# A change to a kernel

A Trainium2 kernel in raw Bass. Each change is traced through the code before it is run; then its result is given, and at the end why.

## The inputs

The reference program's inputs, by name, type and shape:

~~~text
x: float32 [3125, 128]
src: int32 [50000]
dst: int32 [50000]
edge_weight: float32 [50000]
L0_gnn_W: float32 [128, 128]
L0_gnn_a: float32 [256, 1]
L1_gnn_W: float32 [3, 128, 128]
L1_gnn_b: float32 [3, 128]
L2_gnn_W: float32 [5, 256, 256]
L2_gnn_w_ih: float32 [768, 256]
L2_gnn_w_hh: float32 [768, 256]
L2_gnn_b_ih: float32 [768]
L2_gnn_b_hh: float32 [768]
L2_gnn_l0_w: float32 [256, 384]
L2_gnn_l0_b: float32 [256]
L2_gnn_l1_w: float32 [128, 256]
L2_gnn_l1_b: float32 [128]
L3_gnn_W1: float32 [128, 128]
L3_gnn_b1: float32 [128]
L3_gnn_W2: float32 [128, 128]
L3_gnn_b2: float32 [128]
~~~

## The kernel

This version passes the check below. Parts that the changes do not touch are left out, as marked.

~~~python
import concourse.bass as bass
from concourse import mybir
from concourse.alu_op_type import AluOpType as ALU
from contextlib import ExitStack
N, D, E = 3125, 128, 50000
P = 125
T = N // P
CH = 500
NQ = CH // P
NC = N // CH
SC = NC + 1
LANE = 128
ROWS = (4, 4, 4, 4, 3, 3, 3)
FIRST = (0, 4, 8, 12, 16, 19, 22)
CHUNK = [c for c in range(SC) for _ in range(ROWS[c])]
ET = -(-E // LANE)
EG = 4
WIN = 512 // T
NW = -(-N // WIN)
WC = WIN * T
WH = -(-NW // LANE)
ROUND = 1.5 * 2.0 ** 23
S2 = 256
GL, CL = 5, 3
GATES = 3 * S2
# ... lines 26 to 29 left out
SPAN = 3
SB = SPAN * WH
PAD_SRC, PAD_DST = N + 1, -2
BATCH, RD, LEAD = 4, 3, 8
NBATCH = -(-ET // BATCH)
TILES = NBATCH * BATCH
# ... lines 36 to 39 left out
TABLE = ZF * LANE * ZW
# ... lines 41 to 44 left out
RP, RX = 3, 3
assert TABLE >= DUMP + LANE and TABLE >= (N + 3) * N and PAD_SRC * N < DUMP
f32, f16, bf16, i32 = mybir.dt.float32, mybir.dt.float16, mybir.dt.bfloat16, mybir.dt.int32
ACT = mybir.ActivationFunctionType
X = mybir.AxisListType.X
def gnn_kernel(nc, x, src, dst, ew, aW, aA, cW, cB, gW, wih, whh, bih, bhh, l0w, l0b, l1w, l1b,
               w1, b1, w2, b2, out):
    ctx = ExitStack()
    def dram(name, shape, dt=f32):
        return nc.dram_tensor(name, shape, dt).ap()
    WT = dram("WT", (TABLE, 1))
    sD = dram("sD", (1, N))
    digD = dram("digD", (EG * LANE, 8, LANE), f16)
    nearD = dram("nearD", (EG * LANE * LANE, 1))
    scatD = dram("scatD", (LANE, 2, TILES), i32)
    VD = dram("VD", (GL, LANE, 2 * GATES))
    whhD = dram("whhD", (LANE, 2 * GATES))
    l0D = dram("l0D", (LANE, 3 * 256))
    l1D = dram("l1D", (LANE, 2 * LANE))
    w12D = dram("w12D", (LANE, 2 * LANE))
    xhD = dram("xhD", (P, T, D))
    hnD = dram("hnD", (P, T, 2, S2), f16)
    hTD = dram("hTD", (128, 2, N))
    xhTD = dram("xhTD", (128, N))
    x1D = dram("x1D", (P, T, D))
    xh1D = dram("xh1D", (P, T, D))
    x2D = dram("x2D", (P, T, D))
    with ctx:
        def sem(name):
            return ctx.enter_context(nc.semaphore(name))
        banks = ctx.enter_context(nc.psum_tensor("banks", [128, 8, 512], f32))
        PS = [banks[:, i, :] for i in range(8)]
        big = ctx.enter_context(nc.sbuf_tensor("big", [128, T * N // 2 + 1], f32))
        A = big[:].bitcast(f16)[0:P, 0:T * N].rearrange("p (t n) -> p t n", n=N)
        def kept(name, shape, dt=f32):
            return ctx.enter_context(nc.sbuf_tensor(name, shape, dt))
        col = kept("cols", [P, 4, T])
# ... lines 82 to 89 stand in the diff
                ecol = sb("ecol", [128, 4, EG * LANE])
                edges = dict(
                    ecol=ecol,
                    comb=ecol[:, 0],
                    sib=ecol[:, 1],
                    keyc=ecol[:, 2],
                    wc=ecol[:, 3],
                    wp=sb("wp", [128, EG * LANE, 4], bf16),
                    rank=sb("rank", [128, 1], i32),
                    wcol=sb("wcol", [128, 2, SB * LANE]),
                    visits=sb("visits", [1, 4, 160], i32),
                    pairs=sb("pairs", [128, WC], f16),
                    nodes=sb("nodes", [128, P], f16),
                    first=sb("first", [128, NW]),
                    place=sb("place", [128, EG * LANE]),
                    past=sb("past", [128, NW]),
                    dump=sb("dump", [128, 1]),
                    rows=sb("rows", [8, RD, BATCH, 2, LANE], f16),
                    scol=col[:, 0, :],
                    trow=trow,
                    ident=ident,
                    identh=identh)
# ... lines 112 to 121 stand in the diff
    used = [0]
    def sb(name, shape, dt=f32):
        size, at = 1, used[0]
        for n in shape[1:]:
            size *= n
        used[0] += -(-size // (2 if dt == f16 else 1))
        assert used[0] <= T * N // 2, name
        v = big[0:shape[0], at:used[0]]
        if dt != f32:
            v = v.bitcast(dt)
        dims = " ".join(f"d{i}" for i in range(1, len(shape)))
        kw = {f"d{i}": shape[i] for i in range(2, len(shape))}
        return v[:, 0:size].rearrange(f"p ({dims}) -> p {dims}", **kw) if len(shape) > 2 else v[:, 0:size]
    return sb
def root(V_, done, y, v, tmp):
    done(V_.tensor_scalar(y.bitcast(i32), v.bitcast(i32), -0.5, float(0x5F3759DF), ALU.mult, ALU.add))
# ... lines 138 to 141 left out
def prepare(nc, sem, PS, big, edges, x, src, dst, ew, aW, aA, gW, wih, whh, l0w, l1w, w1, w2,
            digD, nearD, VD, whhD, l0D, l1D, w12D, xhD):
    with ExitStack() as c:
        sb = pieces(big)
        (ecol, wcol, wp, rank, visits, scol, trow, ident, identh, pairs, nodes, first, place, past, dump) = (edges[n] for n in (
            "ecol", "wcol", "wp", "rank", "visits", "scol", "trow", "ident", "identh", "pairs", "nodes", "first", "place", "past", "dump"))
# ... lines 148 to 182 left out
        xn = sb("xn", [P, T, D])
        h = sb("h", [P, T, D])
        hT = sb("hT", [128, N])
        stats = sb("stats", [P, T, 6])
# ... lines 187 to 205 left out
        loaded, a_in, w_in, g_in, rest_in, eloaded, ew_in, padded, made, chain = (
            sem(s) for s in ("loaded", "a_in", "w_in", "g_in", "rest_in", "eloaded", "ew_in", "padded", "made", "chain"))
        edge_t, edge_c, w_t, w_c, v_t, v_c, v_st = (
            sem(s) for s in ("edge_t", "edge_c", "w_t", "w_c", "v_t", "v_c", "v_st"))
        x_in, u_t, u_c, red_r, outs, cs_out, gathered, found, row_t, row_c, gath_t, gath_c, h_r, ht_t, ht_c, tr_t, tr_c = (
            sem(s) for s in ("x_in", "u_t", "u_c", "red_r", "outs", "cs_out", "gathered", "found", "row_t", "row_c", "gath_t", "gath_c",
                             "h_r", "ht_t", "ht_c", "tr_t", "tr_c"))
        dve_did = sem("dve_did")
        EDGES, CS, ABC, CAND, UPPER, TILES_, ROWS, REP, SCALED, DIGITS, LESS = range(1, 12)
        MADE, ALL = 7, 17
        def runs(nat, rows, cols, tr, per=4):
# ... lines 217 to 240 left out
        XA, xt = 13, x.rearrange("(k p) d -> p k d", p=P)
        assert VSTEPS <= LATE + SC - 1
        with nc.Block() as block:
# ... lines 244 to 313 left out
            def _(pe):
# ... lines 315 to 329 left out
                def feature_row(ch):
# ... lines 331 to 336 left out
                    nc.tensor.matmul(PS[(0, 5)[ch % 2]][0:P + 1, 0:w], ub[:], hT[:, ch * CH:ch * CH + w], start=True, stop=True).then_inc(tr_t, 1)
                pe.wait_ge(made, MADE)
                pe.wait_ge(loaded, 16)
# ... lines 340 to 356 left out
                pe.wait_ge(edge_c, EG)
# ... lines 358 to 376 left out
                for b in range(SPAN):
                    if b >= 2:
                        pe.wait_ge(gath_c, b - 1)
                    for q in range(2):
                        for hf in range(WH):
                            a = (q * WH + hf) * LANE
                            last = nc.tensor.transpose(PS[6 + b % 2][:, a:a + LANE], gath[:, q, b, hf, :], ident[:])
                    last.then_inc(gath_t, 1)
                pe.wait_ge(gath_c, SPAN)
                for ch in range(SC):
# ... lines 387 to 389 left out
                    for q in range(wid(ch) // P):
                        last = nc.tensor.transpose(PS[6 + ch % 2][:, q * P:(q + 1) * P], h[:, ch * NQ + q, :], ident[0:P, 0:P])
# ... lines 392 to 395 left out
                        feature_row(ch - 1)
                feature_row(SC - 1)
            @block.scalar
            def _(act):
# ... lines 400 to 408 stand in the diff
                    nc.scalar.copy(tr[:, b, a * 128:(a + m) * 128], PS[i % 6][:, 0:m * 128]).then_inc(w_c, 1)
                def folded(i):
                    l, j = i // 4, i % 4
                    act.wait_ge(v_t, i + 1)
# ... lines 413 to 416 left out
                    if j == 3:
# ... lines 418 to 420 left out
                        act.dma_start(VD[l], V[:, l % 2, :]).then_inc(v_st, 16)
                def affine(ch):
                    for q in range(wid(ch) // P):
                        j = ch * NQ + q
                        last = nc.scalar.activation(h[:, j, :], xn[:, j, :], ACT.Relu, bias=st[:, 3, j:j + 1], scale=st[:, 2, j:j + 1])
                    last.then_inc(h_r, 1)
                def turned(ch):
                    act.wait_ge(ht_t, ch + 1)
                    nc.scalar.copy(hT[:, ch * CH:ch * CH + wid(ch)], PS[6 + ch % 2][:, 0:wid(ch)]).then_inc(ht_c, 1)
                weights(0)
                for g in range(EG):
                    act.wait_ge(edge_t, g + 1)
                    nc.scalar.copy(ecol[:, :, g * LANE:(g + 1) * LANE], PS[6 + g % 2][:].rearrange("p (a t) -> p a t", a=4)).then_inc(edge_c, 1)
# ... lines 434 to 459 left out
            def _(dve):
                n = [0]
                def done(ins):
                    n[0] += 1
                    ins.then_inc(chain, 1)
                    dve.wait_ge(chain, n[0])
# ... lines 466 to 468 left out
                V_.scalar_tensor_tensor(near1[:], ef[:, 1], float(N), ef[:, 0], ALU.mult, ALU.add).then_inc(dve_did, 1)
# ... lines 470 to 485 left out
                each = lambda a: a[:, :, None].to_broadcast([128, EG, NW])
                bases = base[:, None, :].to_broadcast([128, EG, NW])
# ... lines 488 to 493 left out
                for g in range(1, EG):
# ... lines 495 to 502 left out
                done(V_.tensor_scalar(tmp[:], tmp[:], -ROUND, None, ALU.add))
                V_.tensor_scalar(digit(2), cs[:, :, 1, :], -float(P // 2 + 1), None, ALU.add)
                V_.tensor_scalar(digit(4), tmp[:], -float(DIGIT // 2), None, ALU.add)
                done(V_.scalar_tensor_tensor(tmp[:], tmp[:], -float(DIGIT), ef[:, 1], ALU.mult, ALU.add))
# ... lines 507 to 517 stand in the diff
                done(V_.memset(rows4[:], 0.0))
                done(V_.tensor_scalar(flat[:, 0:NW], red[:, 0, :], -1.0, FAR, ALU.mult, ALU.add))
                done(V_.tensor_scalar(flat[:, 0:NW], flat[:, 0:NW], float(ET - 1), None, ALU.min))
                done(V_.tensor_scalar(flat[:, 2 * LANE:2 * LANE + NW], red[:, 1, :], -1.0, 0.0, ALU.add, ALU.max))
                done(V_.tensor_tensor(rows4[:], rows4[:], ident[:, None, :].to_broadcast([128, 4, LANE]), ALU.mult))
# ... lines 523 to 530 stand in the diff
                left = [a[:].rearrange("p g e -> p (g e)") for a in (near, part)]
                done(V_.tensor_copy(wp[:, :, 0], w))
                for q in range(2):
# ... lines 534 to 539 stand in the diff
                done(V_.tensor_tensor(edge4[:].rearrange("p (a h) e -> p a h e", a=2), edge4[:].rearrange("p (a h) e -> p a h e", a=2),
                                      low[:, None, :, None].to_broadcast([128, 2, WH, LANE]), ALU.subtract))
                done(V_.tensor_scalar(inside[:], edge4[:], 1.0, None, ALU.is_ge))
                done(V_.scalar_tensor_tensor(inside[:], edge4[:], float(WIN * N), inside[:], ALU.is_le, ALU.mult))
                done(V_.tensor_tensor(inside[:], inside[:], lanes[:], ALU.mult))
# ... lines 545 to 574 left out
                dve.wait_ge(gathered, 16 * SB)
# ... lines 576 to 585 left out
                V_.tensor_copy(vis[:, 1, :], PS[0][0:1, WH * LANE:WH * LANE + NW]).then_inc(row_c, 1)
# ... lines 587 to 600 left out
                def rows_of(lo, hi):
                    for ch in range(lo, hi):
                        dve.wait_ge(tr_t, ch + 1)
                        V_.tensor_copy(trow[:, ch * CH:ch * CH + wid(ch)], PS[(0, 5)[ch % 2]][0:P + 1, 0:wid(ch)]).then_inc(tr_c, 1)
                rows_of(0, SC)
def counts(nc, sem, PS, banks, A, edges, sD, digD, scatD, WT):
    with ExitStack() as c:
        def sb(name, shape, dt=f32):
            return c.enter_context(nc.sbuf_tensor(name, shape, dt))
        scol, trow, comb, sib, keyc, wc, wp, rank, wcol, visits, pairs, nodes, first, place, past, dump = (edges[n] for n in (
# ... lines 611 to 619 left out
        (oh_made, win_r, win_out, late_r, x_made, x_prod, x_added, gap_r, eq_r, eq_used, outs, chain, dve_did) = (sem("w_" + n) for n in names)
        d_in = [sem(f"w_d{i}") for i in range(RD)]
# ... lines 622 to 627 left out
        assert sum(len(v) for v in due.values()) == NBATCH and NBATCH * BATCH == TILES and TILES <= 512
        def rest(eng, window):
            end = eng.value_load(visits[0:1, 3, 0:1], min_val=1, max_val=NW - 1)
# ... lines 631 to 637 left out
        with nc.Block() as block:
# ... lines 639 to 656 left out
            def _(dve):
# ... lines 658 to 667 left out
                def done(ins):
                    n[0] += 1
                    ins.then_inc(chain, 1)
                    dve.wait_ge(chain, n[0])
# ... lines 672 to 678 left out
                V_.tensor_tensor(scat[:, 0, :], wc[:, 0:nt], keyc[:, 0:nt], ALU.add).then_inc(dve_did, 1)
                dve.wait_ge(win_out, NW)
                dve.wait_ge(win_r, NW)
# ... lines 682 to 699 left out
            def _(act):
                def same(b):
# ... lines 702 to 704 left out
                    nc.scalar.activation(eq[:, b % 2].rearrange("p t e -> p (t e)"), PS[2 + b % 2][:], ACT.Relu, bias=1.0, scale=2.0).then_inc(eq_r, 1)
                for w in range(NW):
                    act.wait_ge(win_r, w + 1)
                    nc.scalar.copy(A[:, :, cols(w)], PS[w % 2][0:P, 0:width(w)].rearrange("p (n a) -> p a n", a=T)).then_inc(win_out, 1)
# ... lines 709 to 711 left out
            def _(pe):
                def gap(b):
                    pe.wait_ge(d_in[b % RD], 32 * (b // RD) + 32)
# ... lines 715 to 741 left out
                def more(w, n):
                    v0, v1 = span(pe, w)
                    with pe.Fori(v0, v1) as v:
                        pe.wait_ge(x_made, v + 1)
                        nc.tensor.matmul(PS[0][0:P, 0:WC], ohs[:, 0, 0], ohp[:, 0, 0], start=True, stop=True).then_inc(x_prod, 1)
                rest(pe, more)
class Done:
    def __init__(self, eng, sem):
        self.eng, self.sem, self.n = eng, sem, 0
    def __call__(self, ins, start=None):
        self.n += 1
        ins.then_inc(self.sem, 1)
        self.eng.wait_ge(self.sem, self.n if start is None else start + self.n)
def scatter(nc, pool, sems, lists, scatD, WT, first, end):
    got, added = sems
    stage = (0, SPLIT).index(first)
    pool.dma_start(lists[:], scatD[:, :, first:end]).then_inc(got, 16)
    pool.wait_ge(got, 16 * stage + 16)
    for t in range(first, end):
        nc.gpsimd.indirect_dma_start(out=WT, out_offset=bass.IndirectOffsetOnAxis(ap=lists[:, 0, t - first:t - first + 1], axis=0),
# ... lines 762 to 768 stand in the diff
        zero = sb("zero0", [128, 1, ZN])
        z = sb("z", [P, 2 * NQ, CH])
        half = sb("half", [P, 2, CH])
        XB, TB, HB = RX * NQ * D, RP * CH, NQ * D
        work = sb("work", [128, XB + TB + 3 * HB])
        xh = work[0:P, 0:XB].rearrange("p (r k d) -> p r k d", r=RX, d=D)
        PT = work[0:P, XB:XB + TB].rearrange("p (r n) -> p r n", r=RP)
        hT = work[:, XB + TB:XB + TB + CH]
        e_, y, t = (work[0:P, XB + TB + i * HB:XB + TB + (i + 1) * HB].rearrange("p (k d) -> p k d", d=D) for i in range(3))
        junk = work[0:P, 0:N]
        W = sb("aWs", [128, D])
        mx = sb("mx", [P, 4, T])
        part = sb("part", [P, T, SC])
        den = sb("den", [P, T])
        stats = sb("stats", [P, NQ, 6])
        mv = sb("mv", [P, NQ, 2])
        rs = sb("rsa", [P, 4, NQ])
        far = sb("far", [P, 1])
        nhalf = sb("nhalf", [P, 1])
        oneh = sb("oneh", [P, 1], f16)
        neg = z[:].rearrange("p u n -> p (u n)").bitcast(f16)[:, 0:2 * N].rearrange("p (h n) -> p h n", h=2)
        names = ("made", "loaded", "neg_r", "mx_r", "deg_r", "al_r", "l_r", "e_r", "p_r", "tp_r", "ev_r",
                 "mm_r", "hT_r", "o_r", "y_r", "exp_r", "x_in", "x1_r", "x1_out", "var_r", "rs_r", "deg_c", "xh_r", "xh_out", "chain", "pchain", "zero_r", "zeros")
        (made, loaded, neg_r, mx_r, deg_r, al_r, l_r, e_r, p_r, tp_r, ev_r,
         mm_r, hT_r, o_r, y_r, exp_r, x_in, x1_r, x1_out, var_r, rs_r, deg_c, xh_r, xh_out, chain, pchain, zero_r, zeros) = (sem("a0_" + n) for n in names)
        xh_in = [sem(f"a0_xh{i}") for i in range(RX)]
        xt = x.rearrange("(k p) d -> p k d", p=P)
        rows = ROWS
        segs = [list(range(FIRST[g], FIRST[g] + ROWS[g])) for g in range(SC)]
        steps = [(ch, g) for ch in range(SC) for g in range(SC)]
        units, cells = {}, {}
        for s, (ch, g) in enumerate(steps):
# ... lines 801 to 804 left out
        unit_list, cell_list = list(units), list(cells)
# ... lines 806 to 815 left out
        def cols(g):
            return slice(FIRST[g] * P, (FIRST[g] + ROWS[g]) * P)
        with nc.Block() as block:
            @block.sync
            def _(sp):
                sp.dma_start(W[:], aW).then_inc(loaded, 16)
                def fetch(s):
                    g = steps[s][1]
                    if s >= RX:
                        sp.wait_ge(mm_r, cells_of(s - RX)[-1] + 1)
                    sp.dma_start(xh[:, s % RX, 0:len(segs[g]), :], xhD[:, segs[g][0]:segs[g][-1] + 1, :]).then_inc(xh_in[s % RX], 16)
                def residual(ch):
                    if ch:
                        sp.wait_ge(xh_r, ch)
                        sp.wait_ge(x1_out, 16 * ch)
                    sp.dma_start(t[:, 0:rows[ch], :], xt[:, FIRST[ch]:FIRST[ch] + rows[ch], :]).then_inc(x_in, 16)
                def stores(ch):
                    tiles = slice(FIRST[ch], FIRST[ch] + rows[ch])
                    sp.wait_ge(x1_r, ch + 1)
                    sp.dma_start(x1D[:, tiles, :], t[:, 0:rows[ch], :]).then_inc(x1_out, 16)
                def normed(ch):
                    tiles = slice(FIRST[ch], FIRST[ch] + rows[ch])
                    sp.wait_ge(xh_r, ch + 1)
                    sp.dma_start(xh1D[:, tiles, :], y[:, 0:rows[ch], :]).then_inc(xh_out, 16)
                def clear(i):
                    sp.dma_start(WT[i * (LANE * ZW):(i + 1) * (LANE * ZW), :].rearrange("(p a w) o -> p a (w o)", p=LANE, w=ZN),
                                 zero[:].to_broadcast([128, ZW // ZN, ZN])).then_inc(zeros, 16)
                sp.wait_ge(zero_r, 1)
# ... lines 844 to 846 left out
                for s, (ch, g) in enumerate(steps):
# ... lines 848 to 855 left out
                    if s % 2 and 18 + s // 2 < ZF:
                        clear(18 + s // 2)
                    if ch and g == 5:
                        stores(ch - 1)
# ... lines 860 to 869 stand in the diff
                nc.gpsimd.memset(zero[:], 0.0).then_inc(zero_r, 1)
                nc.gpsimd.memset(far[:], BIG).then_inc(made, 1)
                nc.gpsimd.memset(oneh[:], 1.0).then_inc(made, 1)
                g_ = nc.gpsimd
                dn = Done(pool, pchain)
                dn(g_.memset(nhalf[:], -0.5))
                def inverse_root(y_, v, tmp):
                    dn(g_.tensor_tensor(y_, v, nhalf[:].to_broadcast([P, v.shape[1]]), ALU.pow))
# ... lines 878 to 880 left out
                def factors(ch):
                    k = rows[ch]
                    v, y_, tmp, nb = (rs[:, i, 0:k] for i in range(4))
                    pool.wait_ge(var_r, ch + 1)
                    if ch:
                        pool.wait_ge(xh_r, ch)
# ... lines 887 to 890 left out
                    g_.tensor_tensor(nb, tmp, y_, ALU.mult).then_inc(rs_r, 1)
                for ch in range(SC):
                    if not ch:
                        pool.wait_ge(deg_c, 1)
# ... lines 895 to 899 left out
            def _(act):
                act.wait_ge(made, 2)
                def shrink(s):
                    g = steps[s][1]
                    if s >= 2:
                        act.wait_ge(l_r, units_to(s - 2))
                    nc.scalar.activation(half[:, s % 2, 0:len(segs[g]) * P], trow[:, cols(g)], ACT.Copy, scale=ALPHA).then_inc(al_r, 1)
                shrink(0)
                for a in range(T):
                    if a >= 2:
                        act.wait_ge(mx_r, a - 1)
                    nc.scalar.activation(neg[:, a % 2, :], A[:, a, :], ACT.Relu, scale=-BIG, bias=far[:]).then_inc(neg_r, 1)
                shrink(1)
                act.wait_ge(mx_r, T + 1)
                def expo(s, q):
                    ch, g = steps[s]
                    w = len(segs[g]) * P
                    act.wait_ge(l_r, units[s, q] + 1)
                    nc.scalar.activation(slot(s, q)[:, 0:w], slot(s, q)[:, 0:w], ACT.Exp,
                                         bias=mx[:, 2, FIRST[ch] + q:FIRST[ch] + q + 1]).then_inc(e_r, 1)
                def evac(e):
                    act.wait_ge(tp_r, e + 1)
                    if e >= RP:
                        act.wait_ge(mm_r, e - RP + 1)
                    nc.scalar.copy(PT[:, e % RP, 0:width(e)], bank(e)[0:P, 0:width(e)]).then_inc(ev_r, 1)
                def turned(ch):
                    act.wait_ge(mm_r, cells[ch, T - 1] + 1)
                    if ch:
                        act.wait_ge(x1_r, ch)
                    nc.scalar.copy(hT[:, 0:rows[ch] * P], PS[ch % 2][:, 0:rows[ch] * P]).then_inc(hT_r, 1)
                def smooth(ch):
                    act.wait_ge(y_r, ch + 1)
# ... lines 932 to 940 stand in the diff
                        expo(s, q)
                        if q == 0 and s and s + 1 < len(steps):
                            shrink(s + 1)
                        if q == 1 and s:
# ... lines 945 to 961 left out
            def _(pe):
# ... lines 963 to 968 left out
                pe.wait_ge(loaded, 16)
                def product(e):
                    ch, j = cell_list[e]
                    s = ch * SC + CHUNK[j]
                    pe.wait_ge(xh_in[s % RX], 16 * (s // RX) + 16)
                    if ch >= 2 and j == 0:
                        pe.wait_ge(hT_r, ch - 1)
                    pe.wait_ge(ev_r, e + 1)
                    nc.tensor.matmul(PS[ch % 2][:, 0:width(e)], xh[:, s % RX, j - FIRST[CHUNK[j]], :], PT[:, e % RP, 0:width(e)],
                                     start=(j == 0), stop=(j == T - 1)).then_inc(mm_r, 1)
                def outer(ch):
                    pe.wait_ge(hT_r, ch + 1)
                    if ch:
                        pe.wait_ge(y_r, ch)
                    for q in range(rows[ch]):
                        last = nc.tensor.matmul(PS[6][0:P, q * D:(q + 1) * D], hT[:, q * P:(q + 1) * P], W[:], start=True, stop=True)
                    last.then_inc(o_r, 1)
# ... lines 986 to 1003 left out
            def _(dve):
# ... lines 1005 to 1013 left out
                s_, top, lift, m = col[:, 0, :], mx[:, 0, :], mx[:, 1, :], mx[:, 2, :]
# ... lines 1015 to 1017 left out
                V_.scalar_tensor_tensor(m, s_, ALPHA, m, ALU.mult, ALU.subtract).then_inc(mx_r, 1)
                dn(V_.tensor_scalar(lift, s_, 1.0 - ALPHA, None, ALU.mult))
                dve.wait_ge(mx_r, T + 1)
                def logit(s, q):
# ... lines 1022 to 1027 left out
                    V_.scalar_tensor_tensor(slot(s, q)[:, 0:w], trow[:, cols(g)], lift[:, FIRST[ch] + q:FIRST[ch] + q + 1],
                                            half[:, s % 2, 0:w], ALU.add, ALU.max).then_inc(l_r, 1)
# ... lines 1030 to 1042 left out
                def scale(ch):
                    k = rows[ch]
                    dve.wait_ge(o_r, ch + 1)
                    if ch:
                        dve.wait_ge(xh_out, 16 * ch)
                    V_.tensor_tensor(y[:, 0:k, :], PS[6][0:P, 0:k * D].rearrange("p (k d) -> p k d", d=D),
                                     den[:, FIRST[ch]:FIRST[ch] + k][:, :, None].to_broadcast([P, k, D]), ALU.mult).then_inc(y_r, 1)
                def shape(ch):
                    k = rows[ch]
                    o, e, x_ = y[:, 0:k, :], e_[:, 0:k, :], t[:, 0:k, :]
                    dve.wait_ge(exp_r, ch + 1)
                    dve.wait_ge(x_in, 16 * ch + 16)
                    dn(V_.tensor_scalar(e, e, 1.0, -1.0, ALU.min, ALU.add))
                    dn(V_.scalar_tensor_tensor(x_, o, 0.0, x_, ALU.max, ALU.add))
                    V_.tensor_tensor(x_, x_, e, ALU.add).then_inc(x1_r, 1)
                    dve.wait_ge(x1_r, ch + 1)
                    for q in range(k):
                        V_.bn_stats(stats[:, q, :], t[:, q, :]).then_inc(chain, 1)
                        dn.n += 1
                    dve.wait_ge(chain, dn.n)
                    if ch:
                        dve.wait_ge(rs_r, ch)
                    for q in range(k):
                        last = V_.bn_aggr(mv[:, q, :], stats[:, q, :])
                    last.then_inc(var_r, 1)
                u = 0
                for s, (ch, g) in enumerate(steps):
# ... lines 1070 to 1074 left out
                    if ch:
                        if g == 1:
                            share(ch - 1)
                        if g == 3:
                            scale(ch - 1)
                        if g == 4:
                            shape(ch - 1)
                    if s == 2:
                        dve.wait_ge(deg_r, 1)
                        V_.tensor_scalar(col[:, 1, :], PS[7][0:P, 0:T], 1.0, None, ALU.add).then_inc(deg_c, 1)
                weigh(u - 1)
# ... lines 1086 to 1092 stand in the diff
        lists1 = sb("lists1", [128, 2, SPLIT], i32)
        words = feat[:].rearrange("p t a d -> p (t a d)")
        xr = words.bitcast(f32).rearrange("p (a t d) -> p a t d", a=2, t=T)[:, 0]
        x2 = words.bitcast(f32).rearrange("p (a t d) -> p a t d", a=2, t=T)[:, 1]
        pair, odd = (words.rearrange("p (a t h d) -> p a t h d", a=2, t=T, h=2)[:, i] for i in range(2))
        G = (sb("G1", [P, T, 2, D], f16)[:], odd)
        aT = sb("aT1", [128, CH])
        W = sb("cWs", [128, CL, D])
        bias = sb("cBs", [P, CL, D])
        y = sb("y1", [P, NQ, D])
        n = sb("n1", [P, NQ, D])
        h = sb("h1", [P, NQ, D])
        hs = sb("hs1", [128, 2, CH])
# ... lines 1106 to 1119 stand in the diff
        tiles_of = lambda s: slice(s % SC * NQ, s % SC * NQ + k_of(s))
        count = lambda s, second: s + 1 if s < B0 else B0 + 2 * (s - B0) + 1 + second
        with nc.Block() as block:
            @block.gpsimd
            def _(pool):
# ... lines 1125 to 1132 stand in the diff
                    sp.wait_ge(var_r, count(s, 1))
                    sp.dma_start(x2D[:, tiles_of(s), :], x2[:, tiles_of(s), :]).then_inc(x2_out, 16)
                def turned_out(s):
                    ch = s - B0
                    w = k_of(s) * P
                    sp.wait_ge(hs_r, ch + 1)
                    for to in (hTD[:, 0, ch * CH:ch * CH + w], xhTD[:, ch * CH:ch * CH + w]):
# ... lines 1140 to 1150 left out
            def _(pe):
                def outer(s):
                    k, l = k_of(s), s // SC
                    pe.wait_ge(aT_r, s + 1)
                    if s >= 2:
                        pe.wait_ge(y_r, s - 1)
                    for q in range(k):
                        last = nc.tensor.matmul(PS[2 + s % 2][0:P, q * D:(q + 1) * D], aT[:, q * P:(q + 1) * P], W[:, l, :], start=True, stop=True)
                    last.then_inc(o_r, 1)
                def turn(s):
                    ch = s - B0
                    pe.wait_ge(n_r, count(s, 1))
# ... lines 1163 to 1167 left out
                for s in range(S):
                    l, ch = divmod(s, SC)
                    w, g = k_of(s) * P, G[l % 2]
                    if s >= 2:
                        pe.wait_ge(aT_r, s - 1)
                    for j in range(T):
                        if not ch and j % NQ == 0:
                            pe.wait_ge(g_r, SC * l + j // NQ + 1)
# ... lines 1176 to 1178 left out
                        if j == 7 and s:
                            if s == 1:
                                pe.wait_ge(loaded, 32)
# ... lines 1182 to 1188 left out
                    last.then_inc(agg_r, 1)
# ... lines 1190 to 1194 left out
            def _(act):
                act.dma_start(W[:], cW.rearrange("l p d -> p l d")).then_inc(loaded, 16)
                act.dma_start(bias[:], cB.rearrange("(o l) d -> o l d", o=1).to_broadcast([P, CL, D])).then_inc(loaded, 16)
                def high(to, t):
                    nc.scalar.activation(to[:, t, 0, :], xr[:, t, :], ACT.Identity, scale=col[:, 3, t:t + 1]).then_inc(hi_r, 1)
# ... lines 1200 to 1203 left out
                def norm1(s):
                    act.wait_ge(nb_r, count(s, 0))
                    for q in range(k_of(s)):
                        last = nc.scalar.activation(n[:, q, :], y[:, q, :], ACT.Identity, bias=st[:, 0, 3, q:q + 1], scale=st[:, 0, 2, q:q + 1])
                    last.then_inc(n_r, 1)
                def norm2(s):
                    act.wait_ge(nb_r, count(s, 1))
# ... lines 1211 to 1213 left out
                    for q in range(k_of(s)):
                        last = nc.scalar.activation(h[:, q, :], x2[:, s % SC * NQ + q, :], ACT.Relu, bias=st[:, 1, 3, q:q + 1], scale=st[:, 1, 2, q:q + 1])
                    last.then_inc(n_r, 1)
                    act.wait_ge(n_r, count(s, 1))
                    nc.scalar.activation(pair[:, tiles_of(s), 0, :], h[:, 0:k_of(s), :], ACT.Copy, scale=UP).then_inc(hi_r, 1)
                def out(s):
                    ch = s - B0
                    act.wait_ge(tr_r, ch + 1)
                    if ch >= 2:
# ... lines 1223 to 1231 stand in the diff
                    l, ch = divmod(s, SC)
                    w = k_of(s) * P
                    act.wait_ge(agg_r, s + 1)
                    if s:
                        act.wait_ge(o_r, s)
                    nc.scalar.activation(aT[:, 0:w], PS[s % 2][:, 0:w], ACT.Copy, scale=1.0 / UP).then_inc(aT_r, 1)
                    act.wait_ge(y_r, s + 1)
                    nc.scalar.activation(y[:, 0:k_of(s), :], y[:, 0:k_of(s), :], ACT.Relu).then_inc(rl_r, 1)
                    if ch and l < CL - 1:
                        highs(s - 1)
                    if ch and l == CL - 1:
# ... lines 1243 to 1246 left out
                    if ch == SC - 1 and l < CL - 1:
# ... lines 1248 to 1253 left out
            def _(dve):
# ... lines 1255 to 1258 left out
                def lows(s):
                    l, ch = divmod(s, SC)
                    dve.wait_ge(hi_r, T + l * T + ch * NQ + k_of(s))
                    for q in range(k_of(s)):
                        last = low(G[(l + 1) % 2], ch * NQ + q)
                    last.then_inc(g_r, 1)
                def front(s):
                    k, l, ch = k_of(s), s // SC, s % SC
                    dve.wait_ge(o_r, s + 1)
                    if s:
                        dve.wait_ge(n_r, count(s - 1, 0))
# ... lines 1270 to 1272 left out
                    last.then_inc(y_r, 1)
                def spread(v, s, second):
                    for q in range(k_of(s)):
                        last = V_.bn_stats(stats[:, q, :], v[:, q, :])
                    dn(last)
                    for q in range(k_of(s)):
                        last = V_.bn_aggr(mv[:, second, q, :], stats[:, q, :])
                    dn(last)
                    V_.tensor_scalar(st[:, second, 0, 0:k_of(s)], mv[:, second, 0:k_of(s), 1], EPS, None, ALU.add).then_inc(var_r, 1)
                def scales(s, second):
                    k = k_of(s)
                    var, sd, inv, nb = (st[:, second, i, 0:k] for i in range(4))
                    dve.wait_ge(var_r, count(s, second))
                    root(V_, dn, inv, var, sd)
                    V_.scalar_tensor_tensor(nb, mv[:, second, 0:k, 0], -1.0, inv, ALU.mult, ALU.mult).then_inc(nb_r, 1)
                def total(s):
                    v = xr[:, tiles_of(s), :]
                    dve.wait_ge(n_r, count(s, 0))
                    V_.tensor_tensor(v, v, n[:, 0:k_of(s), :], ALU.add).then_inc(x_r, 1)
                    dve.wait_ge(x_r, s + 1)
                    if s >= B0:
# ... lines 1294 to 1296 left out
                        spread(u, s, 1)
                def pairs(s):
                    i = s - B0
                    dve.wait_ge(hi_r, T * CL + i + 1)
                    V_.scalar_tensor_tensor(pair[:, tiles_of(s), 1, :], h[:, 0:k_of(s), :], UP, pair[:, tiles_of(s), 0, :],
# ... lines 1302 to 1310 stand in the diff
                dve.wait_ge(loaded, 32)
                for s in range(S):
                    l, ch = divmod(s, SC)
                    front(s)
                    if ch:
                        total(s - 1)
                    dve.wait_ge(rl_r, s + 1)
                    spread(y, s, 0)
                    if ch and l < CL - 1:
                        lows(s - 1)
                    if ch and l == CL - 1:
                        scales(s - 1, 1)
                    scales(s, 0)
                    if ch and l == CL - 1:
                        pairs(s - 1)
                    if ch == SC - 1:
                        total(s)
                        if l < CL - 1:
# ... lines 1329 to 1332 left out
def recurrent(nc, sem, PS, bih, bhh, l0b, l1b, b1, b2, out, scat_sems, scatD, WT, VD, whhD, l0D, l1D, w12D, x2D, xhTD, hnD, hTD,
              big, A, ident, feat):
    with ExitStack() as c:
        def sb(name, shape, dt=f32):
            return c.enter_context(nc.sbuf_tensor(name, shape, dt))
        lists2 = sb("lists2", [128, 2, ET - SPLIT], i32)
        G = feat
# ... lines 1340 to 1350 left out
        (loaded, Ga_in, Gb_in, V_in, H_in, agg_r, aT_r, gate_r, curve_r, state_r, hn_out, tr_r, hi_r, lo_r, st_out, bs_r) = (sem("g_" + n) for n in names)
        rows = (4, 4, 4, 4, 3, 3, 3)
        first = (0, 4, 8, 12, 16, 19, 22)
# ... lines 1354 to 1362 left out
        r_r, z_r, n_r = (lambda m, i=i: 3 * m + i for i in range(1, 4))
        u1, u2, d_r, dz_r, hn_r = (lambda m, i=i: 5 * m + i for i in range(1, 6))
        RING, HR = 5, 3
        tb = pieces(big)
        L0, L1, W = tb("L0", [128, 3, 256]), tb("L1", [128, 2, 128]), tb("W3", [128, 2, D])
        bl0, bl1 = tb("bl0", [128, 2]), tb("bl1", [128, 1])
        bb, ones = tb("bb", [2, NQ, D]), tb("ones", [2, P])
        hT = tb("hT3", [128, HR, 2, CH])
# ... lines 1371 to 1374 left out
        xc = tb("xc3", [P, T, D])
        x3T = tb("x3T", [128, N])
        st = tb("st3", [P, 4, NQ])
        stats = tb("stats3", [P, NQ, 6])
# ... lines 1379 to 1385 left out
        (dense_in, x3_in, m0, a0, m1, a1, tr, x_r, chain, nb_r, xh_r, t2, t2c,
         agg, a_r, b_r, o_g, o_r, out0, out1, w_used, small, o1) = (sem("t_" + n) for n in names)
        w_in = [sem(f"t_w{i}") for i in range(RING)]
        h_in = [sem(f"t_h{i}") for i in range(HR)]
# ... lines 1390 to 1393 left out
        with nc.Block() as block:
# ... lines 1395 to 1716 left out
            def _(dve):
# ... lines 1718 to 1722 left out
                def low(l, ch, hf):
# ... lines 1724 to 1727 left out
                    if ch >= KEPT:
                        hi, to = (G[:, first[ch]:first[ch] + k, part, hf * 128:(hf + 1) * 128] for part in range(2))
                    else:
                        hi, to = stg[:, 0:k, 0, :], stg[:, 0:k, 1, :]
# ... lines 1732 to 1822 left out
~~~

## The check

Each version is built for the chip and then run in the instruction-level simulator with its race detector on. The run must end, and the outputs must be finite and agree with the reference within bounds. A version can fail by a data race, a semaphore race, a deadlock, NaN or inf, wrong values, a read of memory that it has not written, or a refusal by the build. The simulator fills memory that was never written with NaN and refuses most reads of bytes that still belong to an earlier tile. The race detector takes semaphore waits and drains, with what follows from them, as order. Queue order serves between TensorE's matmuls and transposes, except in the row-tile case below; on another engine it does not order a compute instruction's write after an earlier compute instruction's read, whatever the distance. It also counts as data races, when nothing orders them, two engines on one PSUM bank and 32-partition quadrant, reads included; two matmuls from different row tiles of one tiling mode into one bank and quadrant; and two Pool instructions in which different Q7 cores both read or both write the same 16 partitions, the cores being counted from each operand's start partition. A wait on an engine's compute instruction covers its earlier compute instructions. Most reads of SBUF or PSUM bytes last written under another tensor's name are refused, padding included.

## Change 1, to the kernel above

~~~diff
--- before.py
+++ after.py
@@ -82,8 +82,10 @@
         ident = kept("ident", [128, 128])
         identh = kept("identh", [128, 128], f16)
         scat_sems = [sem("scat_" + n) for n in ("got", "added")]
+        landed = [sem("early_" + n) for n in ("a", "b", "c", "d")]
         with ExitStack() as c0:
-            trow = c0.enter_context(nc.sbuf_tensor("trow", [P + 1, N], f32))
+            room = c0.enter_context(nc.sbuf_tensor("room", [P + 1, T * D], f32))
+            trow = room[:, 0:N]
             with ExitStack() as c:
                 def sb(name, shape, dt=f32):
                     return c.enter_context(nc.sbuf_tensor(name, shape, dt))
@@ -112,10 +114,11 @@
                 prepare(nc, sem, PS, big, edges, x, src, dst, ew, aW, aA, gW, wih, whh, l0w, l1w, w1, w2,
                         digD, nearD, VD, whhD, l0D, l1D, w12D, xhD)
                 counts(nc, sem, PS, banks, A, edges, sD, digD, scatD, WT)
-            attention(nc, sem, PS, x, aW, xhD, x1D, xh1D, A, trow[0:P], ident, identh, col, scat_sems, scatD, WT)
+            attention(nc, sem, PS, x, aW, xhD, x1D, xh1D, A, trow[0:P], ident, identh, col, scat_sems, scatD, WT,
+                      room[0:P, :].rearrange("p (t d) -> p t d", d=D), landed)
         with ExitStack() as c1:
             feat = c1.enter_context(nc.sbuf_tensor("feat", [P, T, 2, S2], f16))
-            convolutions(nc, sem, PS, cW, cB, scat_sems, scatD, WT, xh1D, x1D, x2D, hTD, xhTD, A, ident, identh, col, feat)
+            convolutions(nc, sem, PS, cW, cB, scat_sems, scatD, WT, x1D, x2D, hTD, xhTD, A, ident, identh, col, feat, landed)
             recurrent(nc, sem, PS, bih, bhh, l0b, l1b, b1, b2, out, scat_sems, scatD, WT, VD, whhD, l0D, l1D, w12D, x2D, xhTD, hnD, hTD,
                       big, A, ident, feat)
 def pieces(big):
@@ -400,9 +403,9 @@
                 loads(act, src, ei[:, 0], eloaded)
                 act.dma_start(aWN[:, 0, :], aW).then_inc(loaded, 16)
                 act.dma_start(acol[:], aA.rearrange("(h p) o -> p (h o)", p=128), allow_slow_non_contiguous=True).then_inc(a_in, 16)
+                act.dma_start(xn[:, XA:T], xt[:, XA:T]).then_inc(x_in, 16)
                 act.wait_ge(dve_did, EDGES)
                 act.dma_start(nearD.rearrange("(g t e) o -> t g (e o)", g=EG, t=LANE), near1[:]).then_inc(cs_out, 16)
-                act.dma_start(xn[:, XA:T], xt[:, XA:T]).then_inc(x_in, 16)
                 def weights(i):
                     nat, tr, b, a, m = jobs[i]
                     act.wait_ge(w_t, i + 1)
@@ -507,11 +510,6 @@
                 done(V_.tensor_scalar(digit(5), tmp[:], -float(DIGIT // 2), None, ALU.add))
                 done(V_.scalar_tensor_tensor(tmp[:], cs[:, :, 1, :], -1.0, ef[:, 0], ALU.mult, ALU.add))
                 V_.tensor_scalar(digit(3), tmp[:], 1.0 / P, 1.0 / P - T // 2, ALU.mult, ALU.add).then_inc(dve_did, 1)
-                def spread(lo, hi):
-                    for j in range(lo, hi):
-                        V_.bn_stats(stats[:, j, :], xn[:, j, :])
-                dve.wait_ge(x_in, 32)
-                spread(0, 5)
                 dve.wait_ge(red_r, 1)
                 V_.memset(nil[:], 0.0)
                 flat = rows4[:].rearrange("p a e -> p (a e)")
@@ -523,8 +521,6 @@
                 done(V_.tensor_reduce(tl[:], rows4[:], X, ALU.add))
                 V_.tensor_copy(tli[:], tl[:]).then_inc(dve_did, 1)
                 done(V_.tensor_scalar(tl[:], tl[:], float(LANE), None, ALU.mult))
-                spread(5, T - 1)
-                done(V_.bn_stats(stats[:, T - 1, :], xn[:, T - 1, :]))
                 dve.wait_ge(edge_c, EG)
                 w = ecol[:, 3]
                 V_.tensor_copy(wp[:, :, 3], rank[:].bitcast(f32).to_broadcast([128, EG * LANE]))
@@ -534,6 +530,10 @@
                     done(V_.tensor_tensor(left[q], w, wp[:, :, q], ALU.subtract))
                     w = left[q]
                     done(V_.tensor_copy(wp[:, :, q + 1], w))
+                dve.wait_ge(x_in, 32)
+                for j in range(T):
+                    last = V_.bn_stats(stats[:, j, :], xn[:, j, :])
+                done(last)
                 dve.wait_ge(made, ALL)
                 done(V_.tensor_scalar(low[:], low[:], float(WIN * N), -1.0, ALU.mult, ALU.add))
                 dve.wait_ge(found, 64)
@@ -762,7 +762,8 @@
                                      in_=lists[:, 1, t - first:t - first + 1].bitcast(f32), in_offset=None,
                                      compute_op=ALU.add).then_inc(added, 16)
         pool.wait_ge(added, 16 * (t + 1))
-def attention(nc, sem, PS, x, aW, xhD, x1D, xh1D, A, trow, ident, identh, col, scat_sems, scatD, WT):
+GROUPS = ((0, 0, 2 * NQ), (1, 2 * NQ, 4 * NQ), (2, 4 * NQ, FIRST[SC - 1]))
+def attention(nc, sem, PS, x, aW, xhD, x1D, xh1D, A, trow, ident, identh, col, scat_sems, scatD, WT, early, landed):
     with ExitStack() as c:
         def sb(name, shape, dt=f32):
             return c.enter_context(nc.sbuf_tensor(name, shape, dt))
@@ -860,10 +861,12 @@
                     if ch and g == 6:
                         normed(ch - 1)
                         residual(ch)
+                sp.wait_ge(l_r, len(unit_list))
+                for s_, lo, hi in GROUPS:
+                    sp.wait_ge(xh_out, 16 * (CHUNK[hi - 1] + 1))
+                    sp.dma_start(early[:, lo:hi, :], xh1D[:, lo:hi, :]).then_inc(landed[s_], 16)
                 stores(SC - 1)
-                normed(SC - 1)
                 sp.wait_ge(x1_out, 16 * SC)
-                sp.wait_ge(xh_out, 16 * SC)
                 sp.wait_ge(zeros, 16 * ZF)
             @block.gpsimd
             def _(pool):
@@ -932,9 +935,11 @@
                     nc.scalar.activation(e_[:, 0:rows[ch], :], y[:, 0:rows[ch], :], ACT.Exp).then_inc(exp_r, 1)
                 def affine(ch):
                     act.wait_ge(rs_r, ch + 1)
+                    end = ch == SC - 1
                     for q in range(rows[ch]):
-                        last = nc.scalar.activation(y[:, q, :], t[:, q, :], ACT.Relu, bias=rs[:, 3, q:q + 1], scale=rs[:, 1, q:q + 1])
-                    last.then_inc(xh_r, 1)
+                        last = nc.scalar.activation(early[:, FIRST[ch] + q, :] if end else y[:, q, :], t[:, q, :], ACT.Relu,
+                                                    bias=rs[:, 3, q:q + 1], scale=rs[:, 1, q:q + 1])
+                    last.then_inc(landed[3] if end else xh_r, 1)
                 late = []
                 for s, (ch, g) in enumerate(steps):
                     for q in range(rows[ch]):
@@ -1086,7 +1091,7 @@
                 share(SC - 1)
                 scale(SC - 1)
                 shape(SC - 1)
-def convolutions(nc, sem, PS, cW, cB, scat_sems, scatD, WT, xh1D, x1D, x2D, hTD, xhTD, A, ident, identh, col, feat):
+def convolutions(nc, sem, PS, cW, cB, scat_sems, scatD, WT, x1D, x2D, hTD, xhTD, A, ident, identh, col, feat, landed):
     with ExitStack() as c:
         def sb(name, shape, dt=f32):
             return c.enter_context(nc.sbuf_tensor(name, shape, dt))
@@ -1106,14 +1111,12 @@
         stats = sb("stats1", [P, NQ, 6])
         mv = sb("mv1", [P, 2, NQ, 2])
         st = sb("st1", [P, 2, 4, NQ])
-        names = ("loaded", "xa", "xb", "xc", "hi_r", "g_r", "agg_r", "aT_r", "o_r", "y_r", "rl_r", "var_r", "nb_r", "n_r",
+        names = ("loaded", "hi_r", "g_r", "agg_r", "aT_r", "o_r", "y_r", "rl_r", "var_r", "nb_r", "n_r",
                  "x_r", "chain", "x1_in", "x2_out", "pair_r", "tr_r", "hs_r", "hs_out0", "hs_out1")
-        (loaded, xa, xb, xc, hi_r, g_r, agg_r, aT_r, o_r, y_r, rl_r, var_r, nb_r, n_r,
+        (loaded, hi_r, g_r, agg_r, aT_r, o_r, y_r, rl_r, var_r, nb_r, n_r,
          x_r, chain, x1_in, x2_out, pair_r, tr_r, hs_r, hs_out0, hs_out1) = (sem("c_" + i) for i in names)
         hs_out = (hs_out0, hs_out1)
-        x_in = (xa, xb, xb, xc, xc, xc, xc)
-        groups = ((xa, 0, NQ), (xb, NQ, 3 * NQ), (xc, 3 * NQ, T))
-        assert CL == 3 and SC == len(x_in)
+        assert CL == 3
         S, B0 = CL * SC, (CL - 1) * SC
         rows = [min(NQ, T - ch * NQ) for ch in range(SC)]
         k_of = lambda s: rows[s % SC]
@@ -1125,8 +1128,6 @@
                 scatter(nc, pool, scat_sems, lists1, scatD, WT, 0, SPLIT)
             @block.sync
             def _(sp):
-                for s_, lo, hi in groups:
-                    sp.dma_start(xr[:, lo:hi], xh1D[:, lo:hi]).then_inc(s_, 16)
                 sp.wait_ge(agg_r, B0)
                 sp.dma_start(x2, x1D).then_inc(x1_in, 16)
                 def rows_out(s):
@@ -1223,9 +1224,11 @@
                         act.wait_ge(hs_out[ch % 2], 32 * (ch // 2))
                     nc.scalar.copy(hs[:, ch % 2, 0:k_of(s) * P], PS[4 + ch % 2][:, 0:k_of(s) * P]).then_inc(hs_r, 1)
                 for ch in range(SC):
-                    for s_, lo, hi in groups:
+                    for s_, lo, hi in GROUPS:
                         if lo == ch * NQ:
-                            act.wait_ge(s_, 16)
+                            act.wait_ge(landed[s_], 16)
+                    if ch == FIRST[SC - 1] // NQ:
+                        act.wait_ge(landed[3], 1)
                     for q in range(rows[ch]):
                         high(G[0], ch * NQ + q)
                 for s in range(S):
@@ -1302,9 +1305,11 @@
                                             ALU.mult, ALU.subtract).then_inc(pair_r, 1)
                 for ch in range(SC):
                     dve.wait_ge(hi_r, ch * NQ + rows[ch])
-                    for s_, lo, hi in groups:
+                    for s_, lo, hi in GROUPS:
                         if lo == ch * NQ:
-                            dve.wait_ge(s_, 16)
+                            dve.wait_ge(landed[s_], 16)
+                    if ch == FIRST[SC - 1] // NQ:
+                        dve.wait_ge(landed[3], 1)
                     for q in range(rows[ch]):
                         last = low(G[0], ch * NQ + q)
                     last.then_inc(g_r, 1)
~~~

### Trace

1. Hunks in order.
- H1: new semaphores `landed[0..3]`; `trow` becomes `room[:, 0:N]`, with `room` of shape [126, 3200] f32.
- H2: `attention` receives `early`, a [125, 25, 128] view of `room`, and `landed`; `convolutions` loses `xh1D` and gains `landed`.
- H3: in `prepare`, the ACT load of `xn[:, 13:25]` moves above `wait_ge(dve_did, EDGES)`; semaphore `x_in`.
- H4 to H6: both `spread` calls go; all 25 `bn_stats` run later in one loop after `x_in >= 32`, with `done(last)` on `chain`.
- H7: `GROUPS = ((0,0,8),(1,8,16),(2,16,22))`.
- H8: SP waits on `l_r` and `xh_out`, then loads `xh1D` into `early`; `normed(6)` and the final `xh_out` wait go.
- H9: `affine(6)` writes `early[:, 22:25]` and increments `landed[3]`.
- H10 to H14: the `xa/xb/xc` loads into `xr` go; ACT and DVE wait on `landed` instead.

2. H3. Does the earlier load lose an order it needs? It only leaves a wait on `dve_did`. The SBUF side is `xn`, a piece of `big` that `pieces` places at a rising `used[0]`, so it overlaps no other piece. `x_in` still gains 16 from this DMA, and the `nearD` store keeps its wait.

3. H4 to H6. `chain` loses one `done` and gains one; `n[0]` counts at trace time, so the thresholds follow. `done(last)` waits on the 25th `bn_stats`, and a wait on an engine's compute instruction covers its earlier compute instructions, so `stats[:, 0:25]` is complete for later DVE readers. Does a reader of `stats` sit before the new place? Lines 523 to 539 print none. The removed `wait_ge(x_in, 32)` returns directly above the loop, and the printed DVE lines in between touch `rows4`, `tl`, `wp` and `left`, not `xn`.

4. H8, overwriting `trow`. The printed readers of `trow` are DVE `logit`, which increments `l_r`, and ACT `shrink`, which increments `al_r`. SP waits `l_r >= len(unit_list)`, which covers every `logit`. The last `shrink` is step 48, and `logit` for that step reads its `half` slot. The wait joining them lies in lines 1022 to 1027, which are left out. If it is on `al_r`, the SP wait covers ACT's reads as well.

5. H8, counts. `hi - 1` is 7, 15, 21; `CHUNK` gives 1, 3, 5; the waits are `xh_out >=` 32, 64, 96. `normed(0..5)` run in the loop, so 96 is the full total. Can 32 or 64 be met by different increments? Each `normed(ch)` waits `xh_r >= ch + 1`, from `affine(ch)`, behind `scale(ch)`, which waits `xh_out >= 16 * ch`. The stores are therefore one at a time. The three loads name `landed[0..2]`, one semaphore each.

6. H9. `affine(6)` writes columns 2816 to 3199 of `room`; the DMAs write 0 to 2815, so the two are disjoint. Columns 2816 to 3124 are old `trow`. `affine(6)` waits `rs_r >= 7`, from `factors(6)`, which waits `var_r >= 7`, incremented at the end of `shape(6)`, traced after every `logit`. That chain orders the write after the DVE reads. `xh_r` now ends at 6; `residual(6)` and `factors(6)` wait for 6, and `normed(6)`, the waiter for 7, is gone.

7. H13 and H14, waits. `rows` is 4,4,4,4,4,4,1. `lo == ch * NQ` holds at ch 0, 2 and 4 for `landed[0]`, `[1]`, `[2]`. `FIRST[6] // NQ` is 5, so `landed[3] >= 1` is awaited before tiles 20 to 23. Every threshold equals the semaphore's final value, so none blocks for ever.

8. What do those waits guard? `high` reads `xr[:, t, :]`, where `xr` is a view of `feat` through `words`. `convolutions` is given neither `early` nor `room`. The only printed writer of `xr` before the first `high` was `sp.dma_start(xr[:, lo:hi], xh1D[:, lo:hi])`, and it is removed. The change thus depends on `feat` occupying the bytes that `room` held.

9. Sizes. `room` is 3200 x 4 = 12800 bytes per partition. `feat` is 25 x 2 x 256 x 2 = 25600 bytes, and `xr` is its first half, 12800 bytes, laid out (t d) like `early`. `room` is the first allocation after `identh` inside `c0`; `c0` closes, and `feat` is the first allocation in `c1`. The same start address is likely, though the Trainium skill does not say how addresses are reused.

10. Both cases, followed through. If the addresses coincide, the bytes under `xr[:, 0, :]` were last written by the DMA into `early`, a view of the tensor "room". ACT's `high(G[0], 0)` reads them through the tensor "feat". The check refuses most reads of bytes last written under another tensor's name. If the addresses differ, the bytes are either unwritten or left by another tensor, and the read is again of data this tensor never received. Nothing writes `feat[.., 0:12800 bytes]` before that read: `G[0]` is the separate tensor "G1", and the `x2` load fills the second half after `agg_r >= 14`.

11. An earlier fault? The three DMAs into `early` are not awaited inside `attention`; SP ends on `x1_out` and `zeros`. Their readers wait on `landed` in the next block, and `G1`, `aT1` and the rest are allocated after `feat`, beyond the bytes of `room` if step 9 holds. No other access to those bytes precedes the waits. Is `xh1D[:, 22:25]`, now never written, read? It is passed to no later function, and the loads stop at tile 21.

12. Space. `room` grows by 12800 - 12500 = 300 bytes. The full total cannot be formed from the printed lines. Three semaphores are dropped and four are added.

13. Weighing. The reordering in `prepare` closes on `x_in >= 32` and `done(last)`. The new writes into `room` are ordered by `l_r` and the `rs_r` chain, with the ACT part resting on lines left out, so a race there is only possible. The read in step 10 happens on every schedule: the first `high` reads `feat` bytes last written under the name "room". The forecast is a refused read of another tensor's data at the start of `convolutions`.

Verdict before the run: it reads memory that it has not written, or goes out of bounds (chance of passing: 6 in 100).

### Result

The version read memory that it had not written, or went out of bounds.

~~~text
RuntimeError: Attempt to read data for sbuf tensor feat (id: 43) accessed memory that's potentially conflicting with
  - room (line 87, 
~~~

## Trying a fix

Step 10 found this fault: `feat` (id 43) is read through `xr` over bytes that the three loads and `affine(6)` wrote as `room`, allocated at line 87 of the failing file; the message is cut after that number. One tensor must serve both names. As space is likely short, its second half has to hold scratch until `convolutions`.

~~~diff
--- before.py
+++ after.py
@@ -85,6 +85,9 @@
         landed = [sem("early_" + n) for n in ("a", "b", "c", "d")]
         with ExitStack() as c0:
-            room = c0.enter_context(nc.sbuf_tensor("room", [P + 1, T * D], f32))
-            trow = room[:, 0:N]
+            room = kept("room", [128, 2 * T * D])
+            trow = room[0:P + 1, 0:N]
+            spare = room[:, T * D:2 * T * D]
+            WCW, WPW, VW = 2 * SB * LANE, 2 * EG * LANE, 4 * 160
+            assert WCW + WPW + VW <= T * D
             with ExitStack() as c:
                 def sb(name, shape, dt=f32):
@@ -97,8 +100,8 @@
                     keyc=ecol[:, 2],
                     wc=ecol[:, 3],
-                    wp=sb("wp", [128, EG * LANE, 4], bf16),
+                    wp=spare[:, WCW:WCW + WPW].bitcast(bf16).rearrange("p (e q) -> p e q", q=4),
                     rank=sb("rank", [128, 1], i32),
-                    wcol=sb("wcol", [128, 2, SB * LANE]),
-                    visits=sb("visits", [1, 4, 160], i32),
+                    wcol=spare[:, 0:WCW].rearrange("p (q e) -> p q e", q=2),
+                    visits=spare[0:1, WCW + WPW:WCW + WPW + VW].bitcast(i32).rearrange("p (a n) -> p a n", a=4),
                     pairs=sb("pairs", [128, WC], f16),
                     nodes=sb("nodes", [128, P], f16),
@@ -116,7 +119,7 @@
                 counts(nc, sem, PS, banks, A, edges, sD, digD, scatD, WT)
             attention(nc, sem, PS, x, aW, xhD, x1D, xh1D, A, trow[0:P], ident, identh, col, scat_sems, scatD, WT,
-                      room[0:P, :].rearrange("p (t d) -> p t d", d=D), landed)
+                      room[0:P, 0:T * D].rearrange("p (t d) -> p t d", d=D), landed, spare)
         with ExitStack() as c1:
-            feat = c1.enter_context(nc.sbuf_tensor("feat", [P, T, 2, S2], f16))
+            feat = room[0:P, :].bitcast(f16).rearrange("p (t h d) -> p t h d", h=2, d=S2)
             convolutions(nc, sem, PS, cW, cB, scat_sems, scatD, WT, x1D, x2D, hTD, xhTD, A, ident, identh, col, feat, landed)
             recurrent(nc, sem, PS, bih, bhh, l0b, l1b, b1, b2, out, scat_sems, scatD, WT, VD, whhD, l0D, l1D, w12D, x2D, xhTD, hnD, hTD,
@@ -764,5 +767,5 @@
         pool.wait_ge(added, 16 * (t + 1))
 GROUPS = ((0, 0, 2 * NQ), (1, 2 * NQ, 4 * NQ), (2, 4 * NQ, FIRST[SC - 1]))
-def attention(nc, sem, PS, x, aW, xhD, x1D, xh1D, A, trow, ident, identh, col, scat_sems, scatD, WT, early, landed):
+def attention(nc, sem, PS, x, aW, xhD, x1D, xh1D, A, trow, ident, identh, col, scat_sems, scatD, WT, early, landed, work):
     with ExitStack() as c:
         def sb(name, shape, dt=f32):
@@ -772,14 +775,15 @@
         half = sb("half", [P, 2, CH])
         XB, TB, HB = RX * NQ * D, RP * CH, NQ * D
-        work = sb("work", [128, XB + TB + 3 * HB])
+        assert XB + TB + D + T <= T * D and N <= XB + TB + D
+        tail = sb("tail", [128, 3 * HB])
         xh = work[0:P, 0:XB].rearrange("p (r k d) -> p r k d", r=RX, d=D)
         PT = work[0:P, XB:XB + TB].rearrange("p (r n) -> p r n", r=RP)
-        hT = work[:, XB + TB:XB + TB + CH]
-        e_, y, t = (work[0:P, XB + TB + i * HB:XB + TB + (i + 1) * HB].rearrange("p (k d) -> p k d", d=D) for i in range(3))
+        hT = tail[:, 0:CH]
+        e_, y, t = (tail[0:P, i * HB:(i + 1) * HB].rearrange("p (k d) -> p k d", d=D) for i in range(3))
         junk = work[0:P, 0:N]
-        W = sb("aWs", [128, D])
+        W = work[:, XB + TB:XB + TB + D]
         mx = sb("mx", [P, 4, T])
         part = sb("part", [P, T, SC])
-        den = sb("den", [P, T])
+        den = work[0:P, XB + TB + D:XB + TB + D + T]
         stats = sb("stats", [P, NQ, 6])
         mv = sb("mv", [P, NQ, 2])
@@ -820,5 +824,4 @@
             @block.sync
             def _(sp):
-                sp.dma_start(W[:], aW).then_inc(loaded, 16)
                 def fetch(s):
                     g = steps[s][1]
@@ -915,4 +918,5 @@
                 shrink(1)
                 act.wait_ge(mx_r, T + 1)
+                act.dma_start(W[:], aW).then_inc(loaded, 16)
                 def expo(s, q):
                     ch, g = steps[s]
~~~

Reads through `xr` now meet bytes written under the same tensor. In `prepare` and `counts`, `wcol`, `wp` and `visits` fill exactly the 3200 extra words; in `attention`, `xh`, `PT`, `W` and `den` take 3189, so space stays about level. `junk` overlaps `W`, hence its load after `mx_r` reaches T + 1. Risks: a left-out use that needs a tensor instead of a view, a left-out wait, or a hidden race. Passing is more likely than not. Chance of passing: 71 in 100.

The patched version passed the check.

The run confirms that `early` and `xr` as views of the same first half of one `room` end the refused read, and the check finds no other fault in the patched version, which was not run on a chip. The patch ends the read under another name and makes both views start at one address by construction. If "room" and "feat" already started at one address, this handoff moves the same data as before, and only the check's verdict on it differs. It gives up the early load of `W`, now behind `mx_r`. That space was short, and that every access to `junk` precedes that count, rest on left-out lines. No hunk was tested alone.

## Why change 1 failed

The rule is the check's: most reads of SBUF or PSUM bytes last written under another tensor's name are refused. Before the change, `trow` likely lay under "feat" too, and the removed DMA from `xh1D` rewrote the bytes of `xr` under the name "feat" before the first `high`.

On a chip the values would be right if both tensors start at one address, since `landed` orders these reads after the writes. The message gives no addresses, so harm is unsettled (not run).

The trace in hindsight. Step 10 decided it, building on step 8. The message settles step 9's guess only as far as overlap; equal start addresses stay unshown. Step 4 rested on left-out lines for the wait that orders ACT's `shrink` reads of `trow` before the loads into `early`. The patched version keeps `sp.wait_ge(l_r, len(unit_list))` and the moved `bn_stats` loop and passes, so the check found no race at either place.

To carry over. When a change removes a load and hands data to a later phase in SBUF, check that the writer's view and the reader's view come from one allocated tensor; to this check, a tensor allocated after another is released is a different name, even on the same bytes.
